# A change to a kernel

A Trainium2 kernel in raw Bass. Each change is traced through the code before it is run; then its result is given, and at the end why.

## The inputs

From the reference program:

~~~python
kernel_name = 'mk_gnn_resnorm_d1_gnn_r8_82d4e1'
~~~

The reference program's inputs, by name, type and shape:

~~~text
x: float32 [12500, 128]
src: int32 [200000]
dst: int32 [200000]
edge_attr_42: float32 [200000, 42]
edge_weight: float32 [200000]
node_vec: float32 [12500]
L0_gnn_w_rel1: float32 [10, 128, 128]
L0_gnn_root1: float32 [128, 128]
L0_gnn_b1: float32 [128]
L0_gnn_w_rel2: float32 [10, 128, 128]
L0_gnn_root2: float32 [128, 128]
L0_gnn_b2: float32 [128]
~~~

## The kernel

This version passes the check below. Parts that the changes do not touch are left out, as marked.

~~~python
import concourse.bass as bass
from concourse import mybir
from contextlib import ExitStack
F32 = mybir.dt.float32
BF16 = mybir.dt.bfloat16
I32 = mybir.dt.int32
U32 = mybir.dt.uint32
ALU = mybir.AluOpType
ACT = mybir.ActivationFunctionType
AX = mybir.AxisListType
N = 12500
E = 200000
C = 128
R = 10
MSG = 42
TYPE0 = 16
P = 128
GT = 8
# ... lines 19 to 22 left out
W = 96
U = 4
# ... lines 25 to 45 left out
def general_path(nc, ctx, branch_sems, x, src, dst, edge_attr, w_rel1, root1, b1, w_rel2, root2, b2, out, table1, table2,
# ... lines 47 to 49 left out
    with mem:
        def sb(name, shape, dt=F32):
            return mem.enter_context(nc.sbuf_tensor("g_" + name, shape, dt))
# ... lines 53 to 107 left out
        S = room[:, 0:2 * GT * W].rearrange("p (q j w) -> p q j w", q=2, j=GT)
# ... lines 109 to 158 left out
        agg_ready = sem("agg_ready")
# ... lines 160 to 185 left out
        def load_attr(eng, i, last=False, done=None):
# ... lines 187 to 275 left out
        def general_sp(sp):
# ... lines 277 to 337 left out
            def fin_io(u, last, first):
                if not first:
# ... lines 340 to 363 left out
        def general_act(act):
            a_ = nc.scalar
            def take_xt(b, q, n, used):
                act.wait_ge(xt_ready, b + 1)
                if used is not None:
                    act.wait_ge(root_ready, used)
                a_.copy(h_s[:, q, 0:n], ps_xt[q][:, 0:n]).then_inc(xt_done, 1)
            def take_block(l, u, q, n, first=False):
                b = u * 2 + q
                bt = b + l * NBLOCK
                for k, (o, w) in enumerate(YCHUNK):
                    act.wait_ge(y_ready, bt * 3 + (k + 1))
                    if not first:
# ... lines 377 to 389 left out
            for q in range(2):
                take_block(0, 0, q, P, first=True)
# ... lines 392 to 407 left out
            def next_indices(l, i, s):
                act.wait_ge(agg_ready, i * U + (l * NGROUP + s + 1))
# ... lines 410 to 472 left out
        def general_pe(pe):
            t_ = nc.tensor
            def turn_x(w, r, n=P, first=False):
# ... lines 476 to 478 left out
                if not first:
# ... lines 480 to 494 left out
            turn_x(0, 0, first=True)
            turn_x(0, 1, first=True)
# ... lines 497 to 547 left out
            def aggregate(l, i, s):
# ... lines 549 to 551 left out
                for j in range(GT):
                    last = t_.matmul(sums, lhsT=rows[:, s, j, :], rhs=S[:, s % 2, j, :],
                                     start=(j == 0), stop=(j == GT - 1))
                last.then_inc(agg_ready, 1)
# ... lines 556 to 619 left out
        def general_dve(dve):
# ... lines 621 to 665 left out
            G_ = NGROUP
# ... lines 667 to 675 left out
            first = row_min[:, 0:G_].rearrange("a (i u) -> a i u", u=U)[:, :, 0]
            link(v_.tensor_tensor(row_tmp[:, LAG:TURNS], first[:, LAG:TURNS], turn_min[:, LAG:TURNS], ALU.is_ge))
# ... lines 678 to 691 left out
            def bc1(ap, n, w):
                return ap.rearrange("p (u w) -> p u w", u=1).to_broadcast([P, n, w])
            def make_hit(slot, g):
                return v_.tensor_tensor(hit[:, slot, :, :], bc1(iota_w[:, :], GT, W), bc(tiles(rel_t, g), GT, W),
                                        ALU.is_equal)
            def make_hit_typ(slot, g):
                return v_.tensor_tensor(hit_typ[:, slot, :, :], bc1(iota_r[:, :], GT, R), bc(tiles(typ_t, g), GT, R),
# ... lines 699 to 701 left out
            def make_types(turn, chain, before, used, again=False):
                cols = bass.ds(turn * (U * GT), U * GT)
                def step(n, ins):
                    ins.then_inc(chain, 1)
                    dve.wait_ge(chain, before + (n + 1))
# ... lines 707 to 709 left out
                dve.sem_inc(used, 1)
                step(2, v_.tensor_tensor(ahit[:, :, :], ahit[:, :, :], bc1(rev_r[:, :], U * GT, R), ALU.mult))
# ... lines 712 to 763 left out
            def make_S(i, s):
                return v_.tensor_tensor(S[:, s % 2, :, :], hit[:, s, :, :], bc(tiles(c_t, i * U + s), GT, W),
                                        ALU.mult)
            def add_sums(l, i, s):
                g = i * U + s
                base = dve.value_load(row_base[0:1, bass.ds(g, 1)], min_val=0, max_val=N - 1)
                dve.wait_ge(agg_ready, g + (l * NGROUP + 1))
# ... lines 771 to 776 left out
            with dve.Fori(0, TURNS) as i:
                for s in range(U):
# ... lines 779 to 789 left out
                    make_S(i, s).then_inc(S_ready, 1)
# ... lines 791 to 887 left out
            for start, end, behind in SPANS:
                with dve.Fori(start, end) as i:
                    for s in range(U):
# ... lines 891 to 893 left out
                        make_S(i, s).then_inc(S_ready, 1)
# ... lines 895 to 916 left out
TILES = -(-E // P)
LAPS = 14
HALVES = 2 * LAPS
OCTS = 7
HT = OCTS * GT
HQ = HT // 4
HN = 448
RN = 2 * HN
TPAD = HALVES * HT
QUADS = TPAD // 4
CHUNKS = -(-TILES // P)
FULLT = E // P
HALFT = E - FULLT * P
NATF = (CHUNKS - 1) * P
START = (0, 5, 12, 19)
WIDE = (13, 16, 18, 20)
WN = 20
TCOL = R * WN
QWIN = START[3] + WIDE[3]
USED = (R + 1) * QWIN
RING = RN + QWIN
HE = HT * P
NH = HN // 4
ENDN = N - (HALVES - 1) * HN
ENDE = E - (HALVES - 1) * HE
ENDP = ENDE // HT
ENDJ = ENDE - ENDP * HT
SHORT = TPAD - TILES
REALQ = -(-TILES // 4)
EARLY = 192
# ... lines 947 to 952 stand in the diff
assert 0 < ENDN <= HN and ENDN % 4 == 0 and TPAD >= TILES and SHORT < GT
PE_ = mybir.EngineType.PE
DVE_ = mybir.EngineType.DVE
IN_RANGE = "the flag that chooses this path is computed from the same rows and bounds them"
def gnn_kernel(nc, x, src, dst, edge_attr, w_rel1, root1, b1, w_rel2, root2, b2, out, table1, table2,
               type_row, row_scratch):
    ctx = ExitStack()
    with ctx:
        def sb(name, shape, dt=F32):
            return ctx.enter_context(nc.sbuf_tensor(name, shape, dt))
        def ps(name, shape=(P, 512)):
            return ctx.enter_context(nc.psum_tensor(name, list(shape), F32))
        def sem(name):
            return ctx.enter_context(nc.semaphore(name))
        consts_done = sem("consts_done")
        small_set = sem("small_set")
        pad_set = sem("pad_set")
        first_in = sem("first_in")
        src_in = sem("src_in")
        dst_in = sem("dst_in")
        next_in = sem("next_in")
        quads_in = sem("quads_in")
        nat_ready = sem("nat_ready")
# ... lines 976 to 988 left out
        rows_in = [sem(f"rows_in{k}") for k in range(OCTS)]
# ... lines 990 to 1002 left out
        S_ready = [sem(f"S_ready{o}") for o in range(OCTS)]
        agg_ready = [sem(f"agg_ready{o}") for o in range(OCTS)]
        added = [[sem(f"added{o}_{h}") for h in range(2)] for o in range(OCTS)]
# ... lines 1006 to 1035 left out
        z_mid = sem("z_mid")
        z_sq = sem("z_sq")
        z_var = sem("z_var")
        z_std = sem("z_std")
        z_rstd = sem("z_rstd")
        o_ready = sem("o_ready")
        NCONST = 9
        branch_sems = [attr_max, attr_used, attr_rev, typ_ready, typ_saved, typ_in, typ_turned, comb_ready, typ_taken,
                       comb_saved, comb_in, idx_a, idx_b, *S_ready, *agg_ready, *added[0], *added[1], *added[2],
                       *added[3], *added[4], *added[5], *added[6], fold_read, fold_done, cnt_ready, cnt_saved, cnt_in,
                       *bc_ready, *rc_step, *scaled, ring_zeroed, x_in_done, x_end_in, xt_turned, xt_ready, xt_in, root_done,
                       out_ready, outT_taken, back_turned, h_ready, hT_saved, rows_saved, z_ready, z_sum, z_mid, z_sq,
                       z_var, z_std, z_rstd, o_ready]
        general_pool, general_sp, general_act, general_pe, general_dve = general_path(
            nc, ctx, branch_sems, x, src, dst, edge_attr, w_rel1, root1, b1, w_rel2, root2, b2, out, table1, table2,
            type_row, row_scratch)
        ident = sb("ident", [P, P])
        iota_c = sb("iota_c", [P, TCOL + WN])
        rev_r = sb("rev_r", [P, R])
        p4 = sb("p4", [P, 32])
        base4 = sb("base4", [P, P])
        sel = sb("sel", [CROWS, R, P], BF16)
        zero_f = sb("zero_f", [P, 1])
# ... lines 1059 to 1068 stand in the diff
        base_s = sb("base_s", [P, CHUNKS])
        small = sb("small", [P, 2 * CHUNKS])
        place = sb("place", [P, 4])
        good_p = sb("good_p", [P, 4])
        sorted_p = sb("sorted_p", [P, 1])
        idx_0 = sb("idx_0", [P, GT], U32)
# ... lines 1075 to 1082 stand in the diff
        attr = sb("attr", [P, 2, HT, MSG])
        amax = sb("amax", [P, HT])
        ahit = sb("ahit", [P, HT, R])
        typ_p = sb("typ_p", [P, HT])
# ... lines 1087 to 1093 stand in the diff
        ring = sb("ring", [P, R + 1, RING])
# ... lines 1095 to 1101 stand in the diff
        x_end = sb("x_end", [LATE // 2, 2, C])
        xt_s = sb("xt_s", [P, HN])
        outT = sb("outT", [P, 4 * C])
        h_s = sb("h_s", [NH, 4, C])
        z_s = sb("z_s", [NH, 4, C])
        o_s = h_s
        stat = sb("stat", [NH, 4, 4])
        z_end = sb("z_end", [LATE // 2, 4, C])
        stat_end = sb("stat_end", [LATE // 2, 4, 4])
        spare = attr[:, 0, :, :].rearrange("p t m -> p (t m)")
        outT_end = spare[:, 0:ENDN]
        h_early = spare[0:EARLY // 2, 512:512 + 2 * C].rearrange("p (c d) -> p c d", c=2)
        sq_s = spare[0:NH, 768:768 + 4 * C].rearrange("p (c d) -> p c d", c=4)
        sq_end = spare[0:LATE // 2, 1280:1280 + 2 * C].rearrange("p (c d) -> p c d", c=2)
        rc_f = [z[0:R, :, :].rearrange("p c d -> p (c d)") for z in (z_s, z_end)]
        ps_agg = [ps(f"ps_agg{q}", (P, 2, 512)) for q in range(2)]
        ps_bc = ps("ps_bc", (P, 2, 512))
        ps_out = ps("ps_out")
        ps_iota = ps("ps_iota")
        tp_bank = [ps_agg[q // 2][:, q % 2, :] for q in range(4)]
        late_bc = [ps_bc[:, 0, :], ps_bc[:, 1, :], ps_agg[1][:, 1, :], ps_agg[0][:, 0, :], ps_agg[0][:, 1, :]]
        late_out, late_back = ps_agg[1][:, 0, :], ps_bc[:, 0, :]
        htab, h_ahead = table2[0:N, :], table1[0:N, :]
# ... lines 1125 to 1143 left out
        def is_(b, what):
            return isinstance(b, int) and b == what
        def bc(ap, n, w):
            return ap.rearrange("p (n u) -> p n u", u=1).to_broadcast([P, n, w])
        def bc1(ap, n, w):
            return ap.rearrange("p (u w) -> p u w", u=1).to_broadcast([P, n, w])
        def nodes_of(b):
            return ENDN if is_(b, HALVES - 1) else HN
# ... lines 1152 to 1158 left out
        def quads_of(b, o):
            return 1 if is_(b, HALVES - 1) and o == OCTS - 1 else 2
        assert REALQ == QUADS - 1
        blk = ctx.enter_context(nc.Block())
        @blk.gpsimd
        def _(pool):
# ... lines 1165 to 1178 left out
            for tile, step, count in ((half_row, HN, HALVES), (lap_row, RN, LAPS)):
                g_.iota(tile[:].rearrange("a (l q) -> a l q", l=count), pattern=[[step, count], [0, QUADS // count]],
# ... lines 1181 to 1189 left out
            for o in range(1, OCTS):
# ... lines 1191 to 1197 left out
            with pool.If(fast > 0):
                for l in range(2):
# ... lines 1200 to 1202 left out
                    for b, before, with_it, par, past in halves(pool, l):
                        if l == 0 and is_(b, 0):
                            continue
                        for o in range(OCTS):
                            if o in (0, 4):
                                pool.wait_ge(idx_b if o else idx_a, before)
                                if not isinstance(b, int):
                                    pool.sem_inc(held, 1)
                            if l and is_(b, 0) and o == AHEAD:
                                pool.wait_ge(rows_saved, 16 * PARTS)
                            pool.wait_ge(agg_ready[o], before)
                            if not isinstance(b, int):
                                pool.sem_inc(held, 1)
                            for j in range(GT - SHORT if is_(b, HALVES - 1) and o == OCTS - 1 else GT):
                                gather(l, o, j, idx_s[:, par, o * GT + j:o * GT + j + 1],
                                       h_ahead if is_(b, 0) and o < AHEAD else htab)
        @blk.sync
        def _(sp):
            def load_natural(ap, nat, done):
                tile = nat[:, :, :].bitcast(I32)
                sp.dma_start(tile[:, 0:CHUNKS - 1, 0:P], ap[0:NATF * P].rearrange("(k p c) -> p k c", p=P, c=P)
                             ).then_inc(done, 16)
                sp.dma_start(tile[0:FULLT - NATF, CHUNKS - 1, 0:P],
                             ap[NATF * P:FULLT * P].rearrange("(p c) -> p c", c=P)).then_inc(done, 16)
                sp.dma_start(tile[FULLT - NATF:FULLT - NATF + 1, CHUNKS - 1, 0:HALFT],
                             ap[FULLT * P:E].rearrange("(p c) -> p c", p=1)).then_inc(done, 16)
            def load_attr(b, par):
                if is_(b, HALVES - 1):
# ... lines 1231 to 1254 left out
            with sp.If(fast > 0):
# ... lines 1256 to 1288 left out
                for b, before, with_it, par, past in halves(sp, 0, singly=2):
                    last = is_(b, HALVES - 1)
                    if isinstance(b, int):
                        nth, times = with_it + 1, with_it * 16 + 16
                    else:
                        nth, times = sp.snap(with_it + 1), sp.snap(with_it * 16 + 16)
                    if not (isinstance(b, int) and b >= HALVES - 2):
                        sp.wait_ge(attr_used, with_it)
                        hold(b)
                        load_attr(b + 2, par)
                    if not last:
                        sp.wait_ge(typ_turned, with_it)
                        turn_typ(b + 1, nth, times)
                    if not is_(b, 0):
                        sp.wait_ge(xt_turned, before)
# ... lines 1304 to 1310 left out
                    if not is_(b, 0):
                        save_counts(b - 1, before)
                        save_part(b - 1, 0, HN, before, h_s)
# ... lines 1314 to 1327 left out
                for b, before, with_it, par, past in halves(sp, 1, singly=1):
                    n = nodes_of(b)
                    if not (isinstance(b, int) and b < 2):
                        save_out(b - 2, 0, HN, sp.snap(before - (HALVES + 1)) if not isinstance(b, int) else b - 1, o_s)
# ... lines 1332 to 1338 left out
                    if not is_(b, 0):
                        sp.wait_ge(z_ready, sp.snap(before - HALVES) if not isinstance(b, int) else b)
                        hold(b)
                    load_x(b, EARLY if is_(b, END) else HN)
# ... lines 1343 to 1348 left out
        def _(act):
# ... lines 1350 to 1353 left out
            act.dma_start(first_q[0:1, 0:REALQ - 1].bitcast(I32),
# ... lines 1355 to 1357 left out
            act.dma_start(first_q[0:1, REALQ - 1:REALQ].bitcast(I32), dst[e:e + 1].rearrange("(a b) -> a b", a=1)
                          ).then_inc(quads_in, 16)
            after = nat_d[:, :, P:P + 1].bitcast(I32)
            act.dma_start(after[:, 0:CHUNKS - 1, :],
# ... lines 1362 to 1364 left out
            act.dma_start(after[0:more, CHUNKS - 1, :],
                          dst[(NATF + 1) * P:FULLT * P].rearrange("(p c) -> p c", c=P)[:, 0:1],
                          allow_slow_non_contiguous=True).then_inc(next_in, 16)
            act.dma_start(after[more:more + 1, CHUNKS - 1, :], dst[FULLT * P:FULLT * P + 1].rearrange("(a b) -> a b", a=1)
# ... lines 1369 to 1381 left out
            with act.If(fast > 0):
# ... lines 1383 to 1392 left out
                def take_xt(b, before, with_it):
                    n = nodes_of(b)
                    act.wait_ge(xt_turned, with_it)
                    if not is_(b, 0):
                        act.wait_ge(root_done, before)
# ... lines 1398 to 1434 left out
                for l in range(2):
                    for b, before, with_it, par, past in halves(act, l):
                        last = is_(b, END)
# ... lines 1438 to 1442 left out
                        if not (l == 1 and last):
                            if not (l == 0 and is_(b, 0)):
                                act.wait_ge(agg_ready[6], before)
# ... lines 1446 to 1448 left out
                            if l == 1 or last:
                                act.wait_ge(S_ready[6], before)
# ... lines 1451 to 1456 left out
                        if l == 0 and not is_(b, 0):
                            take_xt(b - 1, prev, before)
                        if not (l == 1 and known and b >= HALVES - 2):
                            act.wait_ge(agg_ready[3], with_it)
# ... lines 1461 to 1463 left out
                        if not is_(b, 0):
                            if not last:
                                clear(1 - par, HN, past)
                            if l == 0:
                                saved = None if is_(b, 1) else (prev * 16 if known else act.snap(prev * 16))
                                take_out(l, b - 1, 0, HN, None if is_(b, 1) else prev, past, saved)
                                take_rows(b - 1, HN, past, saved, h_s)
                            else:
                                take_out(l, b - 1, 0, HN, prev, past, PARTS * 16 if is_(b, 1) else None)
                                made = b if known else act.snap(before - HALVES)
# ... lines 1474 to 1476 left out
                        if l == 0 and not last:
                            act.wait_ge(comb_ready, with_it + 1 if known else act.snap(with_it + 1))
# ... lines 1479 to 1501 left out
        def _(pe):
            t_ = nc.tensor
            pe.wait_ge(consts_done, NCONST)
            def turn(nat, n):
                for q, bank in enumerate(tp_bank):
                    if n:
                        pe.wait_ge(turn_taken, q + 1)
                    for c in range(min(4, CHUNKS - 4 * q)):
# ... lines 1510 to 1514 left out
            t_.matmul(ps_out[:, 0:CHUNKS], lhsT=base4[:, :], rhs=nat_d[:, :, 0], start=True, stop=True
                      ).then_inc(base_turned, 1)
            pe.wait_ge(nat_ready, 3)
            turn(nat_r, 1)
            pe.wait_ge(nat_ready, 4)
            t_.transpose(ps_bc[0:1, 0, 0:P], sorted_p[:, 0:1], ident[:, :]).then_inc(row_turned, 1)
            pe.wait_ge(flags_done, 1)
            fast = pe.value_load(flag_i[0:1, 0:1], min_val=0, max_val=1)
            with pe.If(fast < 1):
                pe.wait_ge(clean, 1)
                general_pe(pe)
            with pe.If(fast > 0):
                def hold(b):
                    if not isinstance(b, int):
                        pe.sem_inc(held, 1)
                def turn_types(made, times, b=0):
                    pe.wait_ge(typ_in, times)
                    if made is not None:
                        pe.wait_ge(scaled[4], made)
                    hold(b)
                    t_.transpose(ps_bc[:, 0, 0:HT], typ_n[:, :], ident[0:HT, 0:HT]).then_inc(typ_turned, 1)
                def aggregate(l, b, par, o, h):
                    bank = ps_agg[(par + o) % 2][:, h, :]
                    used = (R + 1 - l) * QWIN
                    t_.matmul(bank[:, 0:used], lhsT=zero_b[:, 0:P], rhs=zero_b[:, 0:used], start=True, stop=False)
                    sums = bank[:, 0:R * QWIN].rearrange("p (r n) -> p r n", n=QWIN)
                    for j in range(4):
# ... lines 1542 to 1548 stand in the diff
                            ins = t_.matmul(bank[:, R * QWIN + lo:R * QWIN + lo + w],
                                            lhsT=hit_typ[:, par, t * R:t * R + P], rhs=hit[:, par, t, 0:w],
                                            start=False, stop=(j == 3))
                    if h == quads_of(b, o) - 1:
                        ins.then_inc(agg_ready[o], 1)
                def spread(l, k, made, counts):
                    if k == 0:
                        pe.wait_ge(*((cnt_ready, made) if l == 0 else (cnt_in, counts)))
                    else:
                        pe.wait_ge(scaled[k - 1], made)
                    for c in range(2):
                        ins = t_.matmul(ps_bc[:, c, 0:HN], lhsT=sel[:, 2 * k + c, :], rhs=rc_b[:, 0:HN],
                                        start=True, stop=True)
                    ins.then_inc(bc_ready[k], 1)
                def spread_part(l, lo, n, k, made, bank, free):
                    if l == 0:
                        pe.wait_ge(cnt_ready, made)
                    else:
                        pe.wait_ge(cnt_in, HALVES * 16)
                    pe.wait_ge(*free)
                    for c in range(2):
                        ins = t_.matmul(bank[:, c * n:(c + 1) * n], lhsT=sel[:, 2 * k + c, :],
                                        rhs=rc_b[:, lo:lo + n], start=True, stop=True)
                    ins.then_inc(bc_ready[k], 1)
                def spread_late(l, k):
                    early, late, sums = l * PARTS + END + 1, (l + 1) * PARTS, (l + 1) * HALVES
                    free = ((scaled[4], early), (scaled[3], early), (added[4][1], sums), (added[5][0], sums),
                            (added[5][1], sums))
# ... lines 1577 to 1598 left out
                def transform(l, lo, n, what, made, bank=ps_out):
                    for r in what:
# ... lines 1601 to 1603 left out
                        else:
                            if r % 2 == 0:
                                pe.wait_ge(scaled[r // 2], made)
                            ins = t_.matmul(bank[:, 0:n], lhsT=wall[l][:, r, :], rhs=mean[:, r, lo:lo + n],
# ... lines 1608 to 1639 left out
                for l in range(2):
# ... lines 1641 to 1644 left out
                    for b, before, with_it, par, past in halves(pe, l):
                        known = isinstance(b, int)
                        last = is_(b, END)
                        n = l * HALVES
                        landed = with_it * P if known else pe.snap(with_it * P)
                        some = not is_(b, 0)
                        prev = past - 1 if known else pe.snap(past - 1)
                        if known:
                            done, times = before - n, (before - n) * 16
                        elif l:
                            done = pe.snap(before - HALVES)
                            times = pe.snap(done * 16)
                        else:
                            done, times = before, pe.snap(before * 16)
                        for o in range(OCTS):
                            pe.wait_ge(S_ready[o], with_it)
                            if o == OCTS - 1 and (l or last):
                                gone = SHORT * 16 * (l + last)
                                pe.wait_ge(rows_in[o], landed - gone if known else pe.snap(landed - gone))
                            elif l and is_(b, 0) and o < AHEAD:
                                pe.wait_ge(rows_mended, o + 1)
                                if o + 1 < AHEAD:
                                    rows_of_late(o + 1)
# ... lines 1668 to 1673 stand in the diff
                                types = END_TYPES if last else TYPES
                                if some and (o, h) in types:
                                    if o == 2 and h == 0:
                                        if l == 0:
                                            pe.wait_ge(xt_ready, before)
                                        else:
                                            pe.wait_ge(xt_in, times)
                                            if not is_(b, 1):
                                                pe.wait_ge(z_ready, done - 1 if known else pe.snap(done - 1))
                                    transform(l, 0, HN, types[o, h], past)
                                if some and (o, h) == ((3, 1) if last else (4, 1)):
                                    turn_back(0, HN, past)
                                if last and (o, h) == (3, 1):
                                    first_part(l, past)
                                if last and (o, h) == (4, 0):
                                    turn_back(0, EARLY, past + 1)
                                if last and l:
                                    for k in {(4, 1): (0, 1), (5, 0): (2,), (5, 1): (3, 4)}.get((o, h), ()):
                                        spread_late(l, k)
                            if l == 0 and o == 0 and some:
                                pe.wait_ge(x_in_done, times)
                                if not is_(b, 1):
                                    pe.wait_ge(h_ready, prev)
                                turn_x(x_in, 0, HN).then_inc(xt_turned, 1)
                            if l == 0 and o == 5 and not last:
                                turn_types(before if some else None,
                                           with_it * 16 + 16 if known else pe.snap(with_it * 16 + 16), b)
                            if l == 0 and o == 0 and some:
                                pe.wait_ge(typ_taken, with_it)
# ... lines 1703 to 1706 left out
                    pe.wait_ge(added[OCTS - 1][0], (l + 1) * HALVES)
# ... lines 1708 to 1711 left out
        def _(dve):
# ... lines 1713 to 1718 left out
            v_.memset(nat_s[:, CHUNKS - 1, :].bitcast(I32), 0).then_inc(pad_set, 1)
            v_.memset(nat_d[:, CHUNKS - 1, :].bitcast(I32), int(PADDST)).then_inc(pad_set, 1)
            v_.memset(first_q[:, :].bitcast(I32), N).then_inc(pad_set, 1)
# ... lines 1722 to 1736 left out
            by_half = [row[:, :].rearrange("a (b q) -> a b q", q=HQ) for row in (low_row, high_row)]
            link(v_.memset(low_row[:, :], 0.0))
            link(v_.memset(high_row[:, :], float(RN - QWIN)))
# ... lines 1740 to 1743 left out
            link(v_.tensor_scalar(rising[:, 0, 0:32], p4[:, :], 0.0, None, ALU.is_ge))
            link(v_.scalar_tensor_tensor(out=rising[:, 0, 0:32], in0=p4[:, :], scalar=4.0, in1=rising[:, 0, 0:32],
                                         op0=ALU.is_lt, op1=ALU.mult))
            link(v_.tensor_tensor(rising[:, 0, 0:32], rising[:, 0, 0:32], p4[:, :], ALU.mult))
            link(v_.tensor_reduce(out=m, in_=rising[:, 0, 0:32], op=ALU.add, axis=AX.X))
            link(v_.tensor_scalar(tmp, m, 1.0, 2.0, ALU.is_ge, ALU.mult))
            link(v_.scalar_tensor_tensor(out=shift, in0=m, scalar=-7.0, in1=tmp, op0=ALU.mult, op1=ALU.add))
            link(v_.tensor_scalar(shift, shift, float(TCOL), None, ALU.add))
            link(v_.tensor_scalar(tmp, m, -1.0, 0.0, ALU.add, ALU.max))
            link(v_.scalar_tensor_tensor(out=end, in0=m, scalar=3.0, in1=tmp, op0=ALU.mult, op1=ALU.subtract))
            link(v_.tensor_scalar(end, end, float(TCOL + WIDE[0]), None, ALU.add))
# ... lines 1755 to 1759 left out
            link(v_.tensor_copy(small[:, 0:CHUNKS], ps_out[:, 0:CHUNKS]))
            link(v_.scalar_tensor_tensor(out=base_s[:, :], in0=small[:, 0:CHUNKS], scalar=PADDST / 2,
                                         in1=small[:, 0:CHUNKS], op0=ALU.is_lt, op1=ALU.mult))
            link(v_.scalar_tensor_tensor(out=nat_r[:, :, :], in0=nat_d[:, :, 0:P], scalar=shift,
                                         in1=bc(base_s[:, :], CHUNKS, P), op0=ALU.add, op1=ALU.subtract))
            dve.sem_inc(nat_ready, 1)
            link(v_.tensor_tensor(rising, nat_d[:, :, 1:P + 1], nat_d[:, :, 0:P], ALU.is_ge))
            link(v_.tensor_reduce(out=good_p[:, 0:1], in_=mean[:, :, :].rearrange("p r n -> p (r n)")[:, 0:CHUNKS * P],
                                  op=ALU.min, axis=AX.X))
            link(v_.scalar_tensor_tensor(out=small[:, 0:CHUNKS], in0=nat_d[:, :, 0], scalar=PADDST / 2,
                                         in1=nat_d[:, :, P - 1], op0=ALU.is_ge, op1=ALU.add))
            link(v_.tensor_tensor(small[:, 0:CHUNKS], small[:, 0:CHUNKS], nat_d[:, :, 0], ALU.is_gt))
            link(v_.tensor_reduce(out=good_p[:, 1:2], in_=small[:, 0:CHUNKS], op=ALU.min, axis=AX.X))
            link(v_.tensor_scalar(small[:, 0:CHUNKS], nat_r[:, :, 0], float(TCOL), None, ALU.is_ge))
            link(v_.tensor_reduce(out=good_p[:, 2:3], in_=small[:, 0:CHUNKS], op=ALU.min, axis=AX.X))
# ... lines 1775 to 1789 left out
            link(v_.tensor_copy(first_q[:, :], first_q[:, :].bitcast(I32)))
            u0, u1, u2 = (row_u[:, k * QUADS:(k + 1) * QUADS] for k in range(3))
            link(v_.tensor_tensor(u0, first_q[:, :], half_row[:, :], ALU.subtract))
            link(v_.tensor_tensor(u1, u0, low_row[:, :], ALU.is_ge))
            link(v_.tensor_reduce(out=flag[:, 0:1], in_=u1, op=ALU.min, axis=AX.X))
            link(v_.tensor_tensor(u1, u0, high_row[:, :], ALU.is_le))
            link(v_.tensor_reduce(out=flag[:, 1:2], in_=u1, op=ALU.min, axis=AX.X))
            link(v_.tensor_tensor(u0, first_q[:, :], lap_row[:, :], ALU.subtract))
# ... lines 1798 to 1807 left out
            link(v_.tensor_copy(ps_iota[:, 0:TCOL + WN], iota_c[:, :]))
# ... lines 1809 to 1822 left out
            with dve.If(fast > 0):
                def hold(b):
                    if not isinstance(b, int):
                        dve.sem_inc(held, 1)
                def make_types(par, landed, nth, saved):
                    a = attr[:, par, :, TYPE0:TYPE0 + R]
                    dve.wait_ge(attr_in[par], landed)
                    v_.tensor_reduce(out=amax[:, :], in_=a, op=ALU.max, axis=AX.X).then_inc(attr_max, 1)
                    dve.wait_ge(attr_max, nth)
                    v_.tensor_tensor(ahit[:, :, :], a, bc(amax[:, :], HT, R), ALU.is_equal).then_inc(attr_used, 1)
                    dve.wait_ge(attr_used, nth)
                    v_.tensor_tensor(ahit[:, :, :], ahit[:, :, :], bc1(rev_r[:, :], HT, R), ALU.mult
                                     ).then_inc(attr_rev, 1)
                    dve.wait_ge(attr_rev, nth)
                    if saved is not None:
                        dve.wait_ge(typ_saved, saved)
                    v_.tensor_reduce(out=typ_p[:, :], in_=ahit[:, :, :], op=ALU.max, axis=AX.X).then_inc(typ_ready, 1)
                def take_types(b, par, nth, saved):
                    cols = bass.ds(b * HT, HT)
                    dve.wait_ge(typ_turned, nth)
                    if saved is not None:
                        dve.wait_ge(comb_saved, saved)
                        hold(b)
                    v_.scalar_tensor_tensor(out=comb_b[:, par, :], in0=ps_bc[:, 0, 0:HT], scalar=-float(WN),
                                            in1=rel_t[:, cols], op0=ALU.mult, op1=ALU.add).then_inc(comb_ready, 1)
                    v_.tensor_tensor(hit_typ[:, par, 0:HT * R].rearrange("p (j r) -> p j r", r=R),
# ... lines 1849 to 1858 stand in the diff
                    planes = R + 1 - l
                    dve.wait_ge(agg_ready[o], with_it)
                    for h in range(quads_of(b, o)):
                        if h or o:
                            dve.wait_ge(added[o if h else o - 1][1 - h], with_it)
                        elif not (l == 0 and is_(b, 0)):
                            dve.wait_ge(added[OCTS - 1][1], before)
                        win = ring[:, 0:planes, bass.ds(pos[2 * o + h], QWIN)]
                        v_.tensor_tensor(win, ps_agg[(par + o) % 2][:, h, 0:planes * QWIN]
                                         .rearrange("p (r n) -> p r n", n=QWIN), win, ALU.add
                                         ).then_inc(added[o][h], 1)
                    if quads_of(b, o) == 1:
                        dve.wait_ge(added[o][0], with_it)
                        dve.sem_inc(added[o][1], 1)
                def fold(l, l_first, before, with_it):
                    over, begin = ring[:, :, RN:RING], ring[:, :, 0:QWIN]
                    dve.wait_ge(added[1][1], with_it)
                    v_.tensor_tensor(begin, begin, over, ALU.add).then_inc(fold_read, 2)
                    dve.wait_ge(fold_read, before)
                    v_.memset(over, 0.0).then_inc(fold_done, 2)
                    dve.wait_ge(fold_done, before)
                def reciprocals(par, lo, n, made, last_made, saved):
                    f0, f1 = (f[:, 0:n] for f in rc_f)
# ... lines 1882 to 1898 left out
                def scale(b, par, lo, n, k, prev, made, bank=None):
# ... lines 1900 to 1904 left out
                    v_.tensor_tensor(mean[:, 2 * k:2 * k + 2, lo:lo + n], counts,
# ... lines 1906 to 1932 left out
                    v_.reciprocal(st[0:p, 3, 0:c], st[0:p, 2, 0:c]).then_inc(z_rstd, 1)
                    dve.wait_ge(z_rstd, nth)
                    if saved is not None:
                        dve.wait_ge(rows_saved, saved)
                    hold(b)
                    v_.tensor_tensor(to, z, st[0:p, 3, 0:c].rearrange("p (c u) -> p c u", u=1)
                                     .to_broadcast([p, c, C]), ALU.mult).then_inc(o_ready, 1)
                def find_late(o):
                    ids, more = late_hits[o % 2]
                    dve.wait_ge(late_src, 16 * max(o + 1, 2))
                    for c, hits in ((1, more), (0, ids)):
                        ins = v_.tensor_scalar(hits, ids.bitcast(I32), p4[0:LATE // 2, 0:1],
                                               float(N - LATE + c * (LATE // 2)), ALU.subtract, ALU.is_equal)
                        if c:
                            ins.then_inc(late_src_read, 1)
                            dve.wait_ge(late_src_read, o + 1)
                    ins.then_inc(late_hit, 1)
                def mend_rows(o):
                    dve.wait_ge(rows_in[o], (HALVES + 1) * P)
                    dve.wait_ge(late_rows, o + 1)
                    have = rows[:, o, :, :].rearrange("p (u j) c -> p u (j c)", u=2)
                    v_.tensor_tensor(have, ps_bc[:, :, :], have, ALU.add).then_inc(rows_mended, 1)
                dve.wait_ge(ring_clear, 1)
# ... lines 1956 to 1962 stand in the diff
                        dve.sem_inc(fold_done, 2)
                        mend_rows(0)
                    for b, before, with_it, par, past in halves(dve, l):
                        known = isinstance(b, int)
                        last = is_(b, HALVES - 1)
                        some = not is_(b, 0)
                        _, pos = nc.values_load_multi_w_load_instructions(
                            pos_i[0:1, bass.ds(b * HQ, HQ)], engines=(DVE_,), min_val=0, max_val=RN - 1,
                            skip_runtime_bounds_check_because=IN_RANGE)
                        prev = past - 1 if known else dve.snap(past - 1)
                        nth = before - HALVES if known else (dve.snap(before - HALVES) if l else None)
                        end = l * PARTS + END + 1
                        for o in range(OCTS):
                            if l == 0 and o == OCTS - 1 and not last:
                                take_types(b + 1, 1 - par, with_it + 1 if known else dve.snap(with_it + 1),
                                           None if is_(b, 0) else before)
                            if last and o == 4:
                                if l == 1:
# ... lines 1981 to 1998 stand in the diff
                                dve.wait_ge(ring_zeroed, before)
                            if l == 1 and last and o == 5:
                                normalise(END - 1, HN, END, (end - 2) * 16)
                                centre(END, EARLY, END + 1, END, end, (x_in_done, 2 * HALVES * 16))
                                spread_of(EARLY, END + 1)
                                normalise(END, EARLY, END + 1, None, to=z_s)
                            if l == 0 and last and o == 5:
                                for k in range(2):
                                    find_late(k)
                            if l == 1 and is_(b, 0) and o + 1 < AHEAD:
                                if o + 1 >= 2:
                                    find_late(o + 1)
                                mend_rows(o + 1)
                            add_sums(l, b, par, o, pos, before, with_it)
                            if some and o == 0 and l == 0:
                                dve.wait_ge(added[0][1], with_it)
                                reciprocals(1 - par, 0, HN, past, None if is_(b, 1) else prev,
                                            None if is_(b, 1) else (prev * 16 if known else dve.snap(prev * 16)))
                            if some and o in (1, 2):
                                scale(b, 1 - par, 0, HN, 2 * o - 1, None, past)
                            if some and o == 1 and par == 0:
                                fold(l, None, before, with_it)
                            if last and o == 3 and l == 0:
                                dve.wait_ge(added[3][1], with_it)
                                reciprocals(1, 0, EARLY, end, end - 1, END * 16)
                            if l == 0 and o == 2 and not last:
                                if known:
                                    landed = 16 * ((b + 1) // 2 + 1) + (16 if b + 1 == END else 0)
                                else:
                                    landed = dve.snap((before + par) * 8 + 16)
                                make_types(1 - par, landed, with_it + 1 if known else dve.snap(with_it + 1),
                                           with_it * 16 if known else dve.snap(with_it * 16))
                            if l == 1 and some:
                                if o == 0 and not is_(b, 1):
                                    normalise(b - 2, HN, nth - 1 if known else dve.snap(nth - 1),
                                              (past - 2) * 16 if known else dve.snap(past * 16 - 32))
                                elif o == 5 and not last:
                                    centre(b - 1, HN, nth, None if is_(b, 1) else (nth - 1 if known else dve.snap(nth - 1)),
                                           past, (x_in_done, before * 16 if known else dve.snap(before * 16)))
                                elif o == (4 if last else 6):
                                    spread_of(HN, nth)
                    late = end + 1
                    dve.wait_ge(added[OCTS - 1][1], (l + 1) * HALVES)
                    if l == 0:
                        reciprocals(1, EARLY, LATE, late, end, END * 16)
                    for k in range(5):
# ... lines 2045 to 2051 stand in the diff
                        dve.wait_ge(z_std, END + 2)
                        v_.reciprocal(stat_end[:, 3, 0:2], stat_end[:, 2, 0:2]).then_inc(z_rstd, 1)
                        dve.wait_ge(z_rstd, END + 2)
                        for c in range(2):
                            v_.tensor_tensor(z_end[:, c, :], z_end[:, c, :],
                                             stat_end[:, 3, c:c + 1].to_broadcast([LATE // 2, C]), ALU.mult
                                             ).then_inc(o_ready, 1)
_INS = ['x', 'src', 'dst', 'edge_attr_42', 'L0_gnn_w_rel1', 'L0_gnn_root1', 'L0_gnn_b1',
        'L0_gnn_w_rel2', 'L0_gnn_root2', 'L0_gnn_b2']
def kernel(**inputs):
    import numpy as _np
    import concourse.bacc as _bacc
    from concourse import mybir as _mybir
    from concourse.bass_utils import run_bass_kernel_spmd as _run
    nc = _bacc.Bacc("TRN2", target_bir_lowering=False, num_devices=1)
    arrays, args = {}, []
    for name in _INS:
        a = _np.ascontiguousarray(inputs[name])
        arrays[f"in_{name}_dram"] = a
        args.append(nc.dram_tensor(f"in_{name}_dram", a.shape, _mybir.dt.from_np(a.dtype), kind="ExternalInput").ap())
    out = nc.dram_tensor("out_0_dram", (N, C), F32, kind="ExternalOutput").ap()
    table1 = nc.dram_tensor("table1", (N * R, C), F32, kind="Internal").ap()
    table2 = nc.dram_tensor("table2", (N * R, C), F32, kind="Internal").ap()
    type_row = nc.dram_tensor("type_row", (NGROUP, GE), F32, kind="Internal").ap()
# ... lines 2076 to 2079 left out
~~~

## The check

Each version is built for the chip and then run in the instruction-level simulator with its race detector on. The run must end, and the outputs must be finite and agree with the reference within bounds. A version can fail by a data race, a semaphore race, a deadlock, NaN or inf, wrong values, a read of memory that it has not written, or a refusal by the build. The simulator fills memory that was never written with NaN and refuses most reads of bytes that still belong to an earlier tile.

## Change 1, to the kernel above

~~~diff
--- before.py
+++ after.py
@@ -947,6 +947,7 @@
 LATE = ENDN - EARLY
 AHEAD = 3
 PARTS = HALVES + 1
+PLACE = (0, 1, 2, 3, 0, 1, 2)
 BAND = 32
 CROWS = 2 * BAND + R
 assert LATE > 0 and LATE % 4 == 0
@@ -1059,10 +1060,6 @@
         zero_b = sb("zero_b", [P, USED + 1], BF16)
         eps = sb("eps", [P, 1])
         bias = [sb(f"bias{l}", [P, 1]) for l in range(2)]
-        half_row = sb("half_row", [1, QUADS])
-        lap_row = sb("lap_row", [1, QUADS])
-        low_row = sb("low_row", [1, QUADS])
-        high_row = sb("high_row", [1, QUADS])
         nat_s = sb("nat_s", [P, CHUNKS, P])
         nat_d = sb("nat_d", [P, CHUNKS, P + 1])
         nat_r = nat_s
@@ -1075,8 +1072,6 @@
         idx_t = sb("idx_t", [P, TPAD], U32)
         rel_t = sb("rel_t", [P, TPAD])
         comb_all = sb("comb_all", [P, TPAD])
-        first_q = sb("first_q", [1, QUADS])
-        row_u = sb("row_u", [1, 3 * QUADS])
         pos_i = sb("pos_i", [1, QUADS], I32)
         flag = sb("flag", [1, 8])
         flag_i = sb("flag_i", [1, 1], I32)
@@ -1087,7 +1082,8 @@
         typ_n = sb("typ_n", [HT, P])
         idx_s = sb("idx_s", [P, 2, HT], U32)
         rows = sb("rows", [P, OCTS, GT, C])
-        S = sb("S", [P, 2, GT, TCOL])
+        S = sb("S", [P, 4, GT, TCOL])
+        first_q = S[0:1, 3, :, :].rearrange("a j c -> a (j c)")[:, 0:QUADS]
         comb_b = sb("comb_b", [P, 2, HT])
         hit = sb("hit", [P, 2, HT, WN], BF16)
         hit_typ = sb("hit_typ", [P, 2, HT * R + P], BF16)
@@ -1095,7 +1091,11 @@
         mean = sb("mean", [P, R, HN])
         rc_b = sb("rc_b", [CROWS, HN], BF16)
         rc_m = sb("rc_m", [R, HN], BF16)
-        rising = mean[:, :, :].rearrange("p r n -> p (r n)")[:, 0:CHUNKS * P].rearrange("p (k c) -> p k c", c=P)
+        mean_f = mean[:, :, :].rearrange("p r n -> p (r n)")
+        rising = mean_f[:, 0:CHUNKS * P].rearrange("p (k c) -> p k c", c=P)
+        row_u = mean_f[0:1, CHUNKS * P:CHUNKS * P + 3 * QUADS]
+        half_row, lap_row, low_row, high_row = (
+            mean_f[0:1, CHUNKS * P + k * QUADS:CHUNKS * P + (k + 1) * QUADS] for k in range(3, 7))
         wall = [sb(f"wall{l}", [P, R, C]) for l in range(2)]
         root = [sb(f"root{l}", [P, C]) for l in range(2)]
         x_in = sb("x_in", [NH, 4, C])
@@ -1542,7 +1542,7 @@
                         jj = 4 * h + j
                         lo, w = START[j], WIDE[j]
                         ins = t_.matmul(sums[:, :, lo:lo + w], lhsT=rows[:, o, jj, :],
-                                        rhs=S[:, (par + o) % 2, jj, :].rearrange("p (r n) -> p r n", n=WN)[:, :, 0:w],
+                                        rhs=S[:, PLACE[o], jj, :].rearrange("p (r n) -> p r n", n=WN)[:, :, 0:w],
                                         start=False, stop=(j == 3 and l == 1))
                         if l == 0:
                             t = o * GT + jj
@@ -1668,6 +1668,10 @@
                             else:
                                 pe.wait_ge(rows_in[o], landed)
                             for h in range(quads_of(b, o)):
+                                if o > 1:
+                                    pe.wait_ge(added[o - 2][h], with_it)
+                                elif l or some:
+                                    pe.wait_ge(added[o + 5][h], before)
                                 aggregate(l, b, par, o, h)
                                 if some and (o, h) in SPREADS:
                                     spread(l, SPREADS[o, h], past, times)
@@ -1849,10 +1853,10 @@
                                      bc(ps_bc[:, 0, 0:HT], HT, R), bc1(rev_r[:, :], HT, R), ALU.is_equal)
                     v_.tensor_tensor(hit[:, par, :, :], bc1(ps_iota[:, TCOL:TCOL + WN], HT, WN),
                                      bc(rel_t[:, cols], HT, WN), ALU.is_equal).then_inc(typ_taken, 1)
-                def make_S(par, o, used, sl):
+                def make_S(par, o, used):
                     if used is not None:
                         dve.wait_ge(used[0], used[1])
-                    v_.tensor_tensor(S[:, sl, :, :], bc1(ps_iota[:, 0:TCOL], GT, TCOL),
+                    v_.tensor_tensor(S[:, PLACE[o], :, :], bc1(ps_iota[:, 0:TCOL], GT, TCOL),
                                      bc(comb_b[:, par, o * GT:(o + 1) * GT], GT, TCOL), ALU.is_equal
                                      ).then_inc(S_ready[o], 1)
                 def add_sums(l, b, par, o, pos, before, with_it):
@@ -1956,7 +1960,8 @@
                 make_types(0, 16, 1, None)
                 take_types(0, 0, 1, None)
                 dve.wait_ge(comb_ready, 1)
-                make_S(0, 0, None, 0)
+                make_S(0, 0, None)
+                make_S(0, 1, None)
                 for l in range(2):
                     if l:
                         dve.sem_inc(fold_read, 2)
@@ -1981,18 +1986,19 @@
                                     centre(END - 1, HN, END, END - 1, past, (x_in_done, before * 16))
                                 for k in range(5):
                                     scale(b, 1, 0, EARLY, k, end - 1, end, ps_bc[:, k % 2, :])
-                            sl = (par + o + 1) % 2
-                            if o < OCTS - 1:
-                                used = (agg_ready[o - 1], with_it) if o else (agg_ready[OCTS - 1], before)
-                                make_S(par, o + 1, None if l == 0 and is_(b, 0) and o == 0 else used, sl)
-                            elif not last:
+                            if o < OCTS - 2:
+                                first = l == 0 and is_(b, 0) and o < 2
+                                make_S(par, o + 2, None if first else (agg_ready[o - 2], with_it) if o > 1 else
+                                       (agg_ready[(6, 3)[o]], before))
+                            elif o == OCTS - 1 and not last:
                                 if l == 1:
                                     fetched = (with_it - HALVES + 1) if known else dve.snap(with_it - (HALVES - 1))
                                     dve.wait_ge(comb_in, fetched)
                                 else:
                                     dve.wait_ge(comb_ready, with_it + 1 if known else dve.snap(with_it + 1))
                                 hold(b)
-                                make_S(1 - par, 0, (agg_ready[o - 1], with_it), sl)
+                                for k in range(2):
+                                    make_S(1 - par, k, (agg_ready[4 + k], with_it))
                             if some and o in (1, 2, 3):
                                 scale(b, 1 - par, 0, HN, 2 * o - 2, None if l == 0 and is_(b, 1) else prev, past)
                             if o == 5 and not (l == 0 and is_(b, 0)) and not (l == 1 and last):
@@ -2045,7 +2051,8 @@
                         scale(END, 1, EARLY, LATE, k, None, late, late_bc[k])
                     if l == 0:
                         dve.wait_ge(comb_in, 1)
-                        make_S(0, 0, (agg_ready[OCTS - 2], HALVES), 0)
+                        for k in range(2):
+                            make_S(0, k, (agg_ready[4 + k], HALVES))
                     else:
                         centre(END, LATE, END + 2, None, late, (x_end_in, 32), z_end, stat_end, x_end, late_back)
                         spread_of(LATE, END + 2, stat_end)
~~~

### Trace

1. Hunks in order.
   - `PLACE = (0, 1, 2, 3, 0, 1, 2)` is added.
   - Tensors `half_row`, `lap_row`, `low_row`, `high_row`, `first_q` and `row_u` are removed.
   - `S` grows from 2 to 4 slots, and `first_q` becomes a view of S slot 3 on partition 0.
   - `row_u` and the four rows become views of `mean`.
   - `aggregate` reads `S[:, PLACE[o]]`.
   - PE gains waits on `added[o - 2][h]` or `added[o + 5][h]`.
   - `make_S` loses `sl` and writes `PLACE[o]`.
   - Two S tiles are made before the loop, and turn o makes S for o+2. Turn 5 makes none; turn 6 makes 0 and 1 of the next half.
   - The end of layer 0 makes S 0 and 1.

2. Sizes. TILES = 1563, CHUNKS = 13, TPAD = 28*56 = 1568, QUADS = 392. `mean` holds 10*448 = 4480 floats. `rising` takes 0..1663, `row_u` 1664..2839, the four rows 2840..4407. Nothing overlaps, and 4407 is below 4480. An S slot is 8*200 = 1600 floats, and `first_q` needs 392. The `good_p` reduce reads `[0:CHUNKS * P]`, so it does not reach the rows.

3. Space. Removed: eight rows of 1568 B, 12544 B. Added: 12800 B. Net +256 B per partition.
   - Small constants through `bias`: 5508. `nat_s` and `nat_d`: 13364. `base_s` to `idx_0`: 224. Total 19096.
   - `idx_t`, `rel_t`, `comb_all`: 18816. `pos_i` and flags: 1604. Total 39516.
   - `attr` through `idx_s`: 22464. `rows`: 28672. `S`: 25600. Total 116252.
   - `comb_b`, `hit`, `hit_typ`: 7680. `ring`: 41140. `mean`: 17920. `rc_*`: 1792. Total 184784.
   - `wall`, `root`: 11264. `x_in` through `stat_end`: 13184. Total 209232.
   
   The Trainium skill gives about 208 KiB usable on SBUF, so about 3600 B remain. Rounding of a few dozen tensors may take some hundreds. Lines 1125 to 1143 are left out, but the unchanged code fitted with 256 B less. No overflow follows.

4. Does a later owner of the borrowed bytes collide? `first_q` is memset by DVE, filled by ACT's DMAs on `quads_in`, then converted and read by DVE inside `link` steps. The first writer of S slot 3 is `make_S(0, 3)` in turn 1 of half 0, on DVE, after the fast flag is known. The rows in `mean` are written by Pool's iota and DVE memsets, and read by DVE before the flag. The first `scale` into `mean` needs `some`, so it is in half 1. The waits for the iota and for `quads_in` lie in left-out lines, but the hunk leaves them in place. No new collision appears.

5. Operands: every view has partition 0 and unit step, `S[0:1, 3, :, :]` collapses contiguous dims, and `.bitcast(I32)` keeps 4 bytes. The Pool iota writes SBUF. Legal.

6. S slot reuse. Who else uses the slot before each write?
   - Turn 2 writes S 4 into slot 0 after `agg_ready[0] >= with_it`; slot 0's reader was oct 0.
   - Turn 3: S 5, slot 1, `agg_ready[1]`. Turn 4: S 6, slot 2, `agg_ready[2]`.
   - Turn 0: S 2, slot 2, `(6, 3)[0] = 6` at `before`; the last reader was oct 6 of the previous half.
   - Turn 1: S 3, slot 3, `agg_ready[3] >= before`.
   - Turn 6: S 0 and 1 of the next half after `agg_ready[4]` and `agg_ready[5]`, the readers of slots 0 and 1.
   
   In half 0 of layer 0, turns 0 and 1 take None: slots 2 and 3 are unread then. In layer 1, half 0, `before` = 28, so turn 0 needs `agg_ready[6] >= 28`. The last half increments it at h = 0 because `quads_of` is 1. Each reader is covered, the increment being on the last matmul of the oct.

7. PSUM banks. S for o is now ready before `add_sums(o-2)`, so the old implication (S made in turn o-1, behind the add of turn o-2) is gone. Can PE write a bank DVE still reads? `bank = ps_agg[(par + o) % 2][:, h, :]`. For o = 4, par 0, the bank is 0; its former user is oct 2, and `added[2][h] >= with_it` covers it. For o = 0, bank par; the previous half has parity 1-par and its oct 5 gives (1-par+5)%2 = par, so `added[5]` is right. For o = 1, oct 6 gives 1-par, also right. In layer 1, half 0, o = 1, h = 1, `added[6][1]` reaches 28 by `dve.sem_inc(added[o][1], 1)` behind a wait on `added[6][0]`, later than the real user's `added[4][1]`. The skill's collision rule between TensorE and VectorE is met.

8. Start of layer 1: the late banks alias `ps_agg`. The DVE scales that read `late_bc` precede both `make_S(0, k)`, so `S_ready[0]` and `S_ready[1]` follow them. `late_out` is read by ACT before outT is turned back on PE by the names; those lines are left out, and the change does not move them.

9. Other implications of the old `S_ready`. Work after an add in turn o-2, or at the head of turn o-1, no longer lies behind it. `spread` waits on `cnt_ready`, `cnt_in` or `scaled[k-1]`; PE waits `typ_taken` in oct 0 for the type transpose's bank; `transform` waits `scaled`; `spread_late` waits its `free` pairs; `rows_of_late` follows `rows_mended`. In layer 1, `scale` k = 4 in turn 3 precedes `added[5]`, which oct 0 of the next half waits for. `centre` in turn 5 of half b precedes the next half's `added[0]`, which oct 2 waits for. The printed readers are held.

10. Is there a cycle? PE at o waits for the add of o-2. Formerly it waited for S made after that add, so the wait is no stronger. DVE's new waits name octs two behind, not one. Layer 1, half 0: PE oct 0 needs `rows_mended >= 1`, made before the loop; oct 1 needs 2, made in turn 0 after `late_rows >= 2`, which PE's `rows_of_late(2-1)` call in oct 0 leads to. That order is unchanged. In the last half, turn 6 makes nothing and oct 6's S comes from turn 4. S counts per half stay one per oct: 0 and 1 from the prior half, 2..6 from turns 0..4; the layer end supplies layer 1's first two. No cycle.

11. `comb_b` for two tiles: turn 6 waits `comb_ready` or `comb_in` before both. ACT's reload waits `S_ready[6] >= before`, and S 6 is still the last S of a half. Each new semaphore wait has a single ordered producer, DVE or PE, so counts are unambiguous.

12. Forecast: no fault is found. The riskiest new access is PE's zeroing matmul into a bank DVE may be adding from; `pe.wait_ge(added[o - 2][h], with_it)` and its `o + 5` branch close it. The remaining doubt is in left-out setup lines that touch `mean` early. A pass is expected.

Verdict before the run: it passes the check (chance of passing: 83 in 100).

### Result

The version passed the check. It also gave the right result on a Trainium2 chip.

## Why change 1 passed

A near version failed with a data race:

~~~text
PsumBankConflict: PSUM bank conflict (core 0): PE WRITE(ps_agg0) and the earlier DVE READ(ps_agg0) both use PSUM bank 0, partitions 0-31, and nothing orders them: the earlier instruction is DVE instruction #79 and engine PE is only synchronized with DVE instructions through #78.
Prior Instruction I-9969 : DVE TensorTensor out=[dt.float32@ring_set:R[DVE_tmp_9972][[10285, 128], [935, 11], [1, 39]]] in=[dt.float32@ps_agg0_set:[[1024, 128], [1, 429]], dt.float32@ring_set:R[DVE_tmp_9972][[10285, 128], [935, 11], [1, 39]]] op=AluOpType.add  update:S[added0_0]++1
[cut]
~~~

From that version to this one:

~~~diff
--- before.py
+++ after.py
@@ -1669,4 +1669,8 @@
                                 pe.wait_ge(rows_in[o], landed)
                             for h in range(quads_of(b, o)):
+                                if o > 1:
+                                    pe.wait_ge(added[o - 2][h], with_it)
+                                elif l or some:
+                                    pe.wait_ge(added[o + 5][h], before)
                                 aggregate(l, b, par, o, h)
                                 if some and (o, h) in SPREADS:
~~~

The change lets DVE build one-hot tiles two octs ahead, in four `S` slots chosen by `PLACE`. Before it, the `make_S` for an oct followed, in DVE order, the `add_sums` that read the bank the oct would reuse, so `S_ready[o]` also told PE the bank was free. Now `make_S(par, o + 2, ...)` in turn `o` comes before that turn's `add_sums`, and `S_ready` no longer says this for octs 1 to 6.

`ps_agg` still has only two tiles, picked by `(par + o) % 2`, so oct 2 of half 0 returns to the banks of oct 0. The added `pe.wait_ge(added[o - 2][h], with_it)` orders PE behind the reader. Across a half, `par` flips and `added[o + 5][h]` at `before` names octs 5 and 6, the last users of the banks for octs 0 and 1.

The near version lacks exactly these four lines. Its message shows a PE write to `ps_agg0` against the DVE add that updates `added0_0`, PE knowing DVE only through #78, one instruction short of #79. The PE instruction is not printed; likely it is the zeroing matmul of oct 2, h = 0. The rule, one bank and quadrant not touched by two engines at once, is the Trainium skill's on PSUM and the message's.

The trace in hindsight. The forecast was right. Step 7 decided it: it saw that the order carried by the old `S_ready` was gone and matched each bank to its former reader. Step 6 closes the slots, each by an `agg_ready` of the oct that last read it. Recounted: 12544 B removed, 12800 B added, 209232 B in all, 4407 below 4480. One sentence of step 10 is false: "DVE's new waits name octs two behind, not one" does not hold for turn 1, which waits on oct 3 of the half before, nor for turn 0, which waits on oct 6 of the half before, nor for the second wait of turn 6, on oct 5; the last two are one behind. The old code had both waits, so no cycle follows. Step 7's "S for o is now ready before `add_sums(o-2)`" is too wide by oct 0, whose tile is made in turn 6 behind the add of oct 5. Steps 4, 8 and 12 rested partly on left-out lines: the setup waits for the iota and `quads_in`, and the late outputs. The passing run settles those for the checker, and the chip gave the right result.

To carry over. When a producer is moved further ahead of its consumer, check what else its semaphore silently ordered: here `S_ready` also freed a PSUM bank, and the deeper `S` buffer needed an explicit wait on `added` because the banks stayed at two tiles.
